# A change to a kernel

A Trainium2 kernel in Tile. Each change is traced through the code before it is run; then its result is given, and at the end why.

## The inputs

From the reference program:

~~~python
kernel_name = 'mk_xattn_seq_d1_seqx_r2_879c67'
_drawn_inputs = setup_inputs
def setup_inputs(seed: int=0):
    np.random.seed(seed)
    _w = jnp.asarray
    def _rec_inputs():
        import jax
        import jax.numpy as jnp
        _rk = jax.random.key(seed)
        x = 7.22e-05 + 1 * jax.random.normal(jax.random.fold_in(_rk, 1), (32, 256, 1024), jnp.float32)
        _lenS = 256 - jax.random.randint(jax.random.fold_in(_rk, 7), (32,), 0, max(1, 256 // 4) + 1, jnp.int32)
        _lenS2 = 256 - jax.random.randint(jax.random.fold_in(_rk, 8), (32,), 0, max(1, 256 // 4) + 1, jnp.int32)
        _ctx_2048P = jax.random.normal(jax.random.fold_in(_rk, 11), (32, 16, 1024), jnp.float32)
        _ctx_2048c = jax.random.dirichlet(jax.random.fold_in(_rk, 511), 0.3 * jnp.ones((16,), jnp.float32), (32, 256))
        _ctx_2048t = jnp.einsum('bsk,bkd->bsd', _ctx_2048c, _ctx_2048P)
        _ctx_2048t = _ctx_2048t * jax.lax.rsqrt(jnp.mean(jnp.square(_ctx_2048t)) + 1e-12) * 0.953939
        ctx_2048 = 4.13588e-05 + 0.999923 * (_ctx_2048t + 0.3 * jax.random.normal(jax.random.fold_in(_rk, 611), (32, 256, 1024), jnp.float32))
        return (x, ctx_2048)
    x, ctx_2048 = _rec_inputs()
    def _L0_xattn_setup():
        import jax, jax.numpy as jnp
        import numpy as np
        B, C, N = (8, 256, 1024)
        key = jax.random.key(seed)
        ks = jax.random.split(key, 7)
        s = 1.0 / np.sqrt(C)
        return {'x': jax.random.normal(ks[0], (B, C, N), dtype=jnp.float32), 'y': jax.random.normal(ks[1], (B, C, N), dtype=jnp.float32), 'w_qk': jax.random.normal(ks[2], (C, C), dtype=jnp.float32) * s, 'w_v': jax.random.normal(ks[3], (C, C), dtype=jnp.float32) * s, 'b_v': jax.random.normal(ks[4], (C,), dtype=jnp.float32) * s, 'w_t': jax.random.normal(ks[5], (C, C), dtype=jnp.float32) * s, 'b_t': jax.random.normal(ks[6], (C,), dtype=jnp.float32) * s}
    _L0_xattn_all = _L0_xattn_setup()
    _L0_xattn_in = {k: v for k, v in _L0_xattn_all.items() if k in ('w_qk', 'w_v', 'b_v', 'w_t', 'b_t')}
    del _L0_xattn_all
    return {'x': x, 'ctx_2048': ctx_2048, 'L0_xattn_w_qk': _L0_xattn_in['w_qk'], 'L0_xattn_w_v': _L0_xattn_in['w_v'], 'L0_xattn_b_v': _L0_xattn_in['b_v'], 'L0_xattn_w_t': _L0_xattn_in['w_t'], 'L0_xattn_b_t': _L0_xattn_in['b_t']}
def setup_inputs(seed=0):
    import zlib
    import numpy as np
    out = dict(_drawn_inputs(seed))
    spreads = {}
    factors = {}
    for name, (base, spread) in spreads.items():
        noise = np.random.default_rng([zlib.crc32(name.encode()), seed]).standard_normal(out[name].shape)
        drawn = base * np.exp(spread * noise) if base else spread * noise
        out[name] = jnp.asarray(drawn.astype(out[name].dtype))
    for name, factor in factors.items():
        out[name] = (out[name] * factor).astype(out[name].dtype)
    return out
~~~

## The kernel

This version passes the check below.

~~~python
from contextlib import ExitStack, nullcontext
import concourse.bass as bass
import concourse.tile as tile
from concourse import mybir
from concourse.bass import ts
from concourse.masks import make_identity
from concourse._compat import with_exitstack
F32 = mybir.dt.float32
AF = mybir.ActivationFunctionType
ALU = mybir.AluOpType
AX = mybir.AxisListType
@with_exitstack
def kernel_body(
    ctx: ExitStack,
    tc: tile.TileContext,
    x: bass.AP,
    y: bass.AP,
    w_qk: bass.AP,
    w_v: bass.AP,
    b_v: bass.AP,
    w_t: bass.AP,
    b_t: bass.AP,
    out: bass.AP,
):
    nc = tc.nc
    B, C, N = x.shape
    P = 128
    KC = C // P
    NT = N // P
    MB = 512
    MH = N // MB
    HT = NT // 2
    EPS = 1e-7
    G32 = 32
    NG = P // G32
    NB = N // G32
    BIG = 3.0e38
    const = ctx.enter_context(tc.tile_pool(name="const", bufs=1))
    xp = ctx.enter_context(tc.tile_pool(name="xp", bufs=2))
    yp = ctx.enter_context(tc.tile_pool(name="yp", bufs=1))
    ps_m = ctx.enter_context(tc.tile_pool(name="ps_m", bufs=8, space=bass.MemoryType.PSUM))
    class InOrder:
        def __init__(self, engine):
            self.engine = engine
            self.last = None
        def __getattr__(self, name):
            def call(*args, **kwargs):
                behind = nullcontext() if self.last is None else tc.issue_after(self.last.ins)
                with behind:
                    self.last = getattr(self.engine, name)(*args, **kwargs)
                return self.last
            return call
    pe, dve, act, pool = (InOrder(g) for g in (nc.tensor, nc.vector, nc.scalar, nc.gpsimd))
    def bank(name):
        return ps_m.tile([P, MB], F32, tag="m", name=name)
    loaded = {}
    def load(tag, b, pieces=1):
        from_, p = (x, xp) if tag == "x" else (y, yp)
        to = p.tile([P, KC, N], F32, tag=tag, name=f"{tag}_{b}")
        from_ = from_[b].rearrange("(k p) n -> p k n", p=P)
        W = KC // pieces
        for j in range(pieces):
            nc.sync.dma_start(to[:, ts(j, W)], from_[:, ts(j, W)])
        loaded[tag, b] = to
    def quarters(from_):
        return from_.rearrange("(k p) (h n) -> p k h n", p=P, h=MH)
    def corners(from_):
        q = quarters(from_)[:, 0, 0, :]
        return bass.AP(
            tensor=q.tensor, offset=q.offset, ap=[q.ap[0], [P * N + MB, 2], q.ap[-1]]
        )
    def accumulate(into, from_):
        return pool.dma_start(into, from_, accum_op=ALU.add)
    ep = ctx.enter_context(tc.tile_pool(name="ep", bufs=1))
    scratch = ep.tile([P, 3, HT, MB], F32, tag="et", name="scratch").rearrange(
        "p j t m -> p (j t) m"
    )
    def room(j):
        return scratch[:, j, : KC * C].rearrange("p (k c) -> p k c", k=KC)
    wqk, wv, wt = room(0), room(1), room(2)
    ident = scratch[:, 3, :P]
    bv = scratch[:, 4, :KC].rearrange("p (k o) -> p k o", o=1)
    bt = const.tile([P, KC, 1], F32, name="bt")
    nbt = const.tile([P, KC, 1], F32, name="nbt")
    uc = const.tile([P, 1, C], F32, name="uc")
    nc.sync.dma_start(wqk, w_qk.rearrange("(k p) c -> p k c", p=P))
    load("x", 0, KC)
    nc.sync.dma_start(wt, w_t.rearrange("(k p) c -> p k c", p=P))
    nc.sync.dma_start(bv, b_v.rearrange("(k p o) -> p k o", p=P, o=1))
    nc.sync.dma_start(wv, w_v.rearrange("(k p) c -> p k c", p=P))
    nc.sync.dma_start(bt, b_t.rearrange("(k p o) -> p k o", p=P, o=1))
    load("y", 0)
    zeros = const.tile([P, MB], F32, name="zeros")
    few = const.tile([P, P], F32, name="few")
    dve.memset(few, 0.0)
    dve.memset(zeros, 0.0)
    parts = const.tile([P, NB, NG + 1], F32, name="parts")
    dve.memset(parts[:, :, NG], EPS)
    idle = bank("idle")
    for _ in range(8):
        pe.matmul(idle[:, :P], few, few, start=True, stop=True)
    make_identity(nc, ident)
    def lefts(name, ps, sign=1.0):
        w = const.tile([P, KC, C], F32, name=name)
        for k in range(KC):
            act.mul(w[:, k, :], ps[k][:, :C], sign)
        sums = const.tile([P, 4, P], F32, name=f"{name}s")
        s1, s2, s3, s4 = (sums[:, j] for j in range(4))
        def stt(out_, block, factor, other, op):
            dve.scalar_tensor_tensor(out_, block, factor * sign, other, ALU.mult, op)
        p11, p12, p21 = ps[0][:, :P], ps[1][:, :P], ps[0][:, P:C]
        a11, a12, a21, a22 = w[:, 0, :P], w[:, 1, :P], w[:, 0, P:], w[:, 1, P:]
        stt(s1, p21, 1.0, a22, ALU.subtract)
        stt(s3, p11, 1.0, a21, ALU.subtract)
        stt(s2, p11, -1.0, s1, ALU.add)
        stt(s4, p12, 1.0, s2, ALU.add)
        return w, (a11, a12, s4, a22, s1, s2, s3)
    pg = [bank(f"pg_{i}") for i in range(KC)]
    for i in range(KC):
        for k in range(KC):
            pe.matmul(
                pg[i][:, :C], wqk[:, k, ts(i, P)], wqk[:, k, :], start=(k == 0), stop=(k == KC - 1)
            )
    _, g_left = lefts("g", pg, -1.0)
    def turned_weights():
        pt = [bank(f"pt_{i}") for i in range(KC)]
        for i in range(KC):
            for k in range(KC):
                pe.transpose(pt[i][:, ts(k, P)], wt[:, k, ts(i, P)], ident)
        return lefts("wtT", pt)
    def value_weights(wtT):
        pw = [bank(f"pw_{i}") for i in range(KC)]
        for i in range(KC):
            for k in range(KC):
                pe.matmul(
                    pw[i][:, :C], wv[:, k, ts(i, P)], wtT[:, k, :], start=(k == 0), stop=(k == KC - 1)
                )
        return lefts("wvtT", pw, -1.0)[1]
    bvb = scratch[:, 6, : KC * P].rearrange("p (k c) -> p k c", k=KC)
    def spread_bias():
        for k in range(KC):
            act.activation(bvb[:, k, :], few, AF.Identity, bias=bv[:, k, :], scale=1.0)
    def value_bias(wtT):
        pb = bank("pb")
        for k in range(KC):
            pe.matmul(
                pb[:, :C], bvb[:, k, :], wtT[:, k, :], start=(k == 0), stop=(k == KC - 1)
            )
        act.mul(uc[:, 0, :], pb[:, :C], -1.0)
        act.mul(nbt[:, :, 0], bt[:, :, 0], -1.0)
    up = ctx.enter_context(tc.tile_pool(name="up", bufs=2))
    one = ctx.enter_context(tc.tile_pool(name="one", bufs=1))
    cp = ctx.enter_context(tc.tile_pool(name="cp", bufs=2))
    sp = ctx.enter_context(tc.tile_pool(name="sp", bufs=4))
    def temp(tag, name):
        return cp.tile([P, MB], F32, tag=tag, name=name)
    def matmul(into, lhs, rhs, onto=False):
        pe.matmul(into, lhs, rhs, start=not onto, stop=True, skip_group_check=onto)
    def summed(tag, b):
        p = up if tag == "x" else one
        s = p.tile([P, 4, MB], F32, tag=f"{tag}s", name=f"{tag}s_{b}")
        t1, t3, t4, t2 = (s[:, j] for j in range(4))
        to = loaded[tag, b]
        b11, b12 = to[:, 0, ts(0, MB)], to[:, 0, ts(1, MB)]
        b21, b22 = to[:, 1, ts(0, MB)], to[:, 1, ts(1, MB)]
        if b == 0:
            pool.tensor_tensor(t1, b11, b12, ALU.add)
            pool.tensor_tensor(t2, b22, t1, ALU.add)
            pool.tensor_tensor(t3, b12, b22, ALU.add)
            pool.tensor_tensor(t4, b21, t2, ALU.add)
            steps = []
        else:
            from_ = (x if tag == "x" else y)[b]
            q = quarters(from_)
            nc.sync.dma_start(s[:, :2], q[:, 0, 1:2, :].to_broadcast([P, 2, MB]))
            nc.sync.dma_start(s[:, 2:], q[:, 1])
            steps = [
                lambda: accumulate(s[:, :2], corners(from_)),
                lambda: accumulate(s[:, 2:], s[:, 0:1].to_broadcast([P, 2, MB])),
                lambda: accumulate(t4, q[:, 1, 1]),
            ]
        return (b11, b21, b22, t4, t1, t2, t3), steps
    class Seven:
        def __init__(self, name, b):
            self.name = name
            self.b = b
        def bank(self, j):
            return bank(f"p{self.name}{j}_{self.b}")
        def kept(self, p, tag):
            s = temp(tag, f"{self.name}{tag}_{self.b}")
            act.copy(s, p)
            return s
        def p1(self):
            self.one = self.bank(1)
            self.product(self.one, 1)
            self.p1s = self.kept(self.one, "p1s")
        def p5(self):
            self.two = self.bank(5)
            self.product(self.two, 5)
            self.p5s = self.kept(self.two, "p5s")
        def p2(self):
            self.three = self.bank(2)
            self.product(self.three, 2)
        def p6(self):
            self.product(self.one, 6, True)
            self.w = self.kept(self.one, "w")
        def p3(self):
            self.product(self.two, 3, True)
        def p7(self):
            self.product(self.one, 7, True)
        def p4(self):
            self.product(self.one, 4, True)
        def c11(self):
            self.combine(0, 0, self.three, self.p1s, ALU.add)
        def c12(self):
            self.combine(0, 1, self.two, self.w, ALU.subtract)
        def c22(self):
            self.combine(1, 1, self.p5s, self.one, ALU.subtract)
    class Keys(Seven):
        def __init__(self, b, xr):
            super().__init__("g", b)
            self.xr = xr
            self.gx = one.tile([P, KC, N], F32, tag="gx", name=f"gx_{b}")
        def product(self, into, j, onto=False):
            matmul(into, g_left[j - 1], self.xr[j - 1], onto)
        def block(self, i, h):
            return self.gx[:, i, ts(h, MB)]
        def combine(self, i, h, in0, in1, op):
            dve.tensor_tensor(self.block(i, h), in0, in1, op)
        def c21(self):
            act.copy(self.block(1, 0), self.one)
        def factors(self):
            a11, a12, a21, a22 = (self.block(i, h) for h, i in ((0, 0), (0, 1), (1, 0), (1, 1)))
            gt = one.tile([P, 4, MB], F32, tag="gt", name=f"gt_{self.b}")
            s1, s2, s3, s4 = (gt[:, j] for j in range(4))
            pool.tensor_tensor(s1, a21, a22, ALU.subtract)
            pool.tensor_tensor(s2, s1, a11, ALU.subtract)
            steps = [
                lambda: pool.tensor_tensor(s4, s2, a12, ALU.add),
                lambda: pool.tensor_tensor(s3, a11, a21, ALU.subtract),
            ]
            return (a11, a12, s4, a22, s1, s2, s3), steps
    class Values(Seven):
        def __init__(self, b, xr):
            super().__init__("u", b)
            self.xr = xr
            self.ut = up.tile([P, NT, C], F32, tag="ut", name=f"ut_{b}")
        def product(self, into, j, onto=False):
            for t in range(HT):
                pe.matmul(
                    into[:, ts(t, P)],
                    self.xr[j - 1][:, ts(t, P)],
                    u_left[j - 1],
                    start=(t == 0 and not onto),
                    stop=(t == HT - 1),
                    skip_group_check=True,
                )
        def tiles(self, p):
            return p.rearrange("p (t c) -> p t c", t=HT)
        def block(self, i, h):
            return self.ut[:, h * HT : h * HT + HT, ts(i, P)]
        def combine(self, i, h, in0, in1, op):
            dve.tensor_tensor(self.block(i, h), self.tiles(in0), self.tiles(in1), op)
        def c21(self):
            act.copy(self.block(1, 0), self.tiles(self.one))
        def bias(self):
            accumulate(self.ut, uc.to_broadcast([P, NT, C]))
        def factors(self):
            us = up.tile([P, 4, HT, P], F32, tag="us", name=f"us_{self.b}")
            s1, s2, s3, s4 = (us[:, j] for j in range(4))
            a11, a12, a21, a22 = (self.block(i, h) for i in range(2) for h in range(2))
            steps = [
                lambda: pool.tensor_tensor(s1, a21, a22, ALU.add),
                lambda: pool.tensor_tensor(s2, s1, a11, ALU.subtract),
                lambda: pool.tensor_tensor(s3, a11, a21, ALU.subtract),
                lambda: pool.tensor_tensor(s4, a12, s2, ALU.subtract),
            ]
            return (a11, a12, s4, a22, s1, s2, s3), steps
    class Energy(Seven):
        def __init__(self, b, t, lhs, rhs):
            super().__init__("e", f"{b}_{t}")
            self.t = t
            self.lhs, self.rhs = lhs, rhs
            self.ends = {}
        def product(self, into, j, onto=False):
            matmul(into, self.rhs[j - 1][:, ts(self.t, P)], self.lhs[j - 1], onto)
        def combine(self, i, h, in0, in1, op):
            n = h * HT + self.t
            nm = sp.tile([P, 1], F32, tag=f"nm{i}", name=f"nm_{self.b}_{h}_{i}")
            dve.tensor_tensor_reduce(
                out=e[:, n, ts(i, MB)],
                in0=in0 if h == 0 else in1,
                in1=in1 if h == 0 else in0,
                scale=1.0,
                scalar=self.ends.get(h, BIG if h == 0 else -BIG),
                op0=op,
                op1=ALU.min if h == 0 else ALU.max,
                accum_out=nm,
            )
            if (i, h) == (1, 1):
                bias = sp.tile([P, 1], F32, tag="bias", name=f"bias_{self.b}")
                dve.tensor_scalar(bias, nm, -1.0, None, ALU.mult)
                nm = bias
            self.ends[h] = nm
        def c21(self):
            self.combine(1, 0, self.one, zeros, ALU.add)
        def exp(self, h):
            n = h * HT + self.t
            rs = sp.tile([P, 1], F32, tag="rs", name=f"rs_{self.b}_{h}")
            act.activation(
                e[:, n, :], e[:, n, :], AF.Exp, bias=self.ends[h], scale=2.0 * h - 1.0, accum_out=rs
            )
            self.rs = rs
        def scale(self, h):
            n = h * HT + self.t
            ri = sp.tile([P, 1], F32, tag=f"ri{n}", name=f"ri_{self.b}_{h}")
            dve.reciprocal(ri, self.rs)
            scales[n] = ri
        def share(self, h):
            n = h * HT + self.t
            self.scale(h)
            dve.scalar_tensor_tensor(acc, e[:, n, :], scales[n], acc, ALU.mult, ALU.add)
    class Attention(Seven):
        def __init__(self, b, xr, ur):
            super().__init__("o", b)
            self.xr, self.ur = xr, ur
            self.left = []
            et = ep.tile([P, 3, HT, MB], F32, tag="et", name=f"et_{b}")
            self.b11, self.b12 = e[:, :HT, ts(0, MB)], e[:, :HT, ts(1, MB)]
            self.b21, self.b22 = e[:, HT:, ts(0, MB)], e[:, HT:, ts(1, MB)]
            self.t1, self.t2, self.t4 = (et[:, j] for j in range(3))
            self.t3 = self.t1
            self.er = self.b11, self.b21, self.b22, self.t4, self.t1, self.t2, self.t3
        def normal(self, half, h, part=None):
            tiles = range(half * HT, half * HT + HT)
            for n in tiles if part is None else tiles[2 * part : 2 * part + 2]:
                cols = e[:, n, ts(h, MB)]
                dve.scalar_tensor_tensor(
                    cols, cols, scales[n], rc[:, ts(h, MB)], ALU.mult, ALU.mult
                )
        def mix(self, out_, in0, in1, op, part=None):
            for j in range(HT // 2) if part is None else (part,):
                two = ts(j, 2)
                dve.tensor_tensor(out_[:, two], in0[:, two], in1[:, two], op)
        def xpart(self, into, j, onto=False):
            pe.matmul(
                into, t_left[j - 1], self.xr[j - 1], start=not onto, stop=False, skip_group_check=True
            )
        def epart(self, into, j, tiles=range(HT)):
            for t in tiles:
                pe.matmul(
                    into,
                    self.ur[j - 1][:, t],
                    self.er[j - 1][:, t],
                    start=False,
                    stop=(t == HT - 1),
                    skip_group_check=True,
                )
        def biased(self, p, tag, bias):
            s = temp(tag, f"o{tag}_{self.b}")
            act.activation(s, p, AF.Identity, bias=bias, scale=1.0)
            return s
        def store(self, i, h, ot):
            nc.sync.dma_start(out[self.b, ts(i, P), ts(h, MB)], ot)
        def combine(self, i, h, in0, in1, op):
            z = temp("z", f"z_{self.b}_{i}_{h}")
            dve.tensor_tensor(z, in0, in1, op)
            self.left.append((i, h, z))
        def put(self):
            i, h, z = self.left.pop(0)
            xt = loaded["x", self.b]
            dve.scalar_tensor_tensor(z, z, 0.0, xt[:, i, ts(h, MB)], ALU.max, ALU.add)
            self.store(i, h, z)
        def c21(self):
            z = temp("z", f"z_{self.b}_1_0")
            act.activation(z, self.one, AF.Relu, bias=bt[:, 1, :], scale=1.0)
            dve.tensor_tensor(z, z, loaded["x", self.b][:, 1, ts(0, MB)], ALU.add)
            self.store(1, 0, z)
        def begin(self):
            self.one, self.two, self.three = self.bank(1), self.bank(5), self.bank(2)
            self.xpart(self.one, 1)
            self.xpart(self.two, 5)
            self.xpart(self.three, 2)
        def run(self, u, before=None):
            self.normal(0, 0)
            self.normal(1, 0)
            for j in range(HT // 2):
                self.normal(0, 1, j)
                self.mix(self.t1, self.b11, self.b12, ALU.add, j)
            if u:
                u.c22()
            if before:
                before.put()
                before.c21()
            self.normal(1, 1)
            self.mix(self.t2, self.t1, self.b22, ALU.subtract)
            self.epart(self.one, 1)
            self.p1s = self.biased(self.one, "p1s", bt[:, 0, :])
            self.epart(self.three, 2)
            self.epart(self.two, 5)
            self.p5s = self.biased(self.two, "p5s", bt[:, 1, :])
            self.xpart(self.one, 6, True)
            if u:
                u.p4()
                u.c21()
                u.c11()
                u.c12()
            self.c11()
            self.put()
            self.xpart(self.two, 3, True)
            self.epart(self.two, 3, (0, 1))
            self.epart(self.one, 6)
            self.w = self.biased(self.one, "w", nbt[:, 0, :])
            self.mix(self.t3, self.b12, self.b22, ALU.subtract)
            self.mix(self.t4, self.b21, self.t2, ALU.subtract)
            self.epart(self.two, 3, (2,))
            if u:
                self.epart(self.two, 3, (3,))
                self.c12()
        def end(self):
            self.xpart(self.one, 4, True)
            self.epart(self.one, 4)
        def finish(self):
            xb = temp("op1s", f"xb_{self.b}")
            act.activation(
                xb, loaded["x", self.b][:, 1, ts(0, MB)], AF.Identity, bias=bt[:, 1, :], scale=1.0
            )
            self.xpart(self.one, 7, True)
            self.epart(self.one, 7)
            self.epart(self.two, 3, (3,))
            self.c22()
            self.put()
            self.c12()
            self.put()
            self.end()
            z = temp("z", f"z_{self.b}_1_0")
            dve.scalar_tensor_tensor(z, self.one, nbt[:, 1, :], xb, ALU.max, ALU.add)
            self.store(1, 0, z)
    def columns(b):
        dve.tensor_reduce(
            parts[:, :, 0],
            acc.rearrange("p (j r) -> p j r", r=G32),
            AX.X,
            ALU.add,
            apply_transpose=True,
        )
    def moved(out_, in_):
        dve.tensor_reduce(out_, in_.unsqueeze(2), AX.X, ALU.add)
    def inverse(b):
        sc = one.tile([P, NB, 1], F32, tag="sc", name=f"sc_{b}")
        s = sc[:, :, 0]
        for a in range(1, NG):
            moved(parts[:G32, :, a], parts[ts(a, G32), :, 0])
        dve.tensor_reduce(s[:G32], parts[:G32], AX.X, ALU.add)
        dve.reciprocal(s[:G32], s[:G32])
        moved(s[G32 : 2 * G32], s[:G32])
        moved(s[2 * G32 :], s[: 2 * G32])
        rc = one.tile([P, NB, G32], F32, tag="rc", name=f"rc_{b}")
        dve.transpose(rc.rearrange("p j r -> p (j r)"), sc.to_broadcast([P, NB, G32]))
        return rc.rearrange("p j r -> p (j r)")
    scales = {}
    load("x", 1)
    xr, _ = summed("x", 0)
    g = Keys(0, xr)
    g.p1()
    g.p5()
    g.p2()
    g.c11()
    g.p6()
    wtT, t_left = turned_weights()
    spread_bias()
    g.p3()
    g.c12()
    g.p7()
    g.c22()
    u_left = value_weights(wtT)
    g.p4()
    g.c21()
    rhs, _ = summed("y", 0)
    lhs, gsteps = g.factors()
    for step in gsteps:
        step()
    gsteps = []
    xn, xsteps = summed("x", 1)
    xsteps[0]()
    u = Values(0, xr)
    u.p1()
    u.p5()
    value_bias(wtT)
    u.p2()
    u.c11()
    u.p6()
    u.p3()
    u.c12()
    u.p7()
    u.c22()
    before = None
    for b in range(B):
        more = b + 1 < B
        pair = []
        for t in range(HT):
            now = Energy(b, t, lhs, rhs)
            pair.append(now)
            now.p1()
            if t > 0:
                pair[t - 1].exp(1)
            now.p5()
            if t == 0:
                if b == 0:
                    u.p4()
                    u.c21()
                    u.bias()
                    xsteps[1]()
                    xsteps[2]()
                elif more:
                    before.end()
                    before.c21()
                    load("x", b + 1)
                e = ep.tile([P, NT, N], F32, tag="e", name=f"e_{b}")
                acc = one.tile([P, N], F32, tag="acc", name=f"acc_{b}")
                ur, usteps = u.factors()
                for step in usteps[:1] + gsteps + usteps[1:]:
                    step()
            if t > 1:
                pair[t - 2].share(0)
            if t == 0:
                now.p6()
            now.p2()
            now.c11()
            if t == 1:
                pair[0].scale(1)
            if t > 1:
                pair[t - 1].share(1)
            if t > 0:
                now.p6()
            if t == 1:
                act.activation(acc, e[:, HT, :], AF.Copy, scale=scales[HT])
            if t > 0:
                pair[t - 1].p4()
                pair[t - 1].c21()
                pair[t - 1].exp(0)
            now.p3()
            now.c12()
            now.p7()
            now.c22()
            if more and b > 0:
                if t == 0:
                    xn, xsteps = summed("x", b + 1)
                else:
                    xsteps[t - 1]()
        last = pair[-1]
        if more:
            g = Keys(b + 1, xn)
            g.p1()
        last.exp(1)
        if more:
            g.p5()
        else:
            before.xpart(before.one, 7, True)
        pair[2].share(0)
        last.p4()
        last.c21()
        last.share(1)
        if more:
            load("y", b + 1)
            rhs, ysteps = summed("y", b + 1)
            g.p6()
        else:
            before.epart(before.one, 7)
        last.exp(0)
        if more:
            g.p2()
            g.c11()
            g.p3()
        else:
            now = Attention(b, xr, ur)
            now.begin()
        last.share(0)
        columns(b)
        if more:
            g.p7()
            g.c12()
            g.c22()
            un = Values(b + 1, xn)
            un.p1()
            un.p5()
            un.p2()
            un.p6()
        else:
            before.c22()
        rc = inverse(b)
        if more:
            un.p3()
            g.p4()
            g.c21()
            un.p7()
            lhs, gsteps = g.factors()
        if more:
            now = Attention(b, xr, ur)
            now.begin()
            ysteps[0]()
            now.run(un)
            if b + 2 < B:
                now.xpart(now.one, 7, True)
                now.epart(now.one, 7)
                now.c22()
                now.put()
            now.put()
            ysteps[1]()
            un.bias()
            ysteps[2]()
            before = now
            xr, u = xn, un
        else:
            before.end()
            now.run(None, before)
            now.finish()
_INS = [
    "x", "ctx_2048", "L0_xattn_w_qk", "L0_xattn_w_v", "L0_xattn_b_v", "L0_xattn_w_t", "L0_xattn_b_t",
]
_OUTS = [((32, 256, 1024), "float32")]
def kernel(**inputs):
    import numpy as _np
    import concourse.bacc as _bacc
    import concourse.tile as _tile
    from concourse import mybir as _mybir
    from concourse.bass_utils import run_bass_kernel_spmd as _run
    nc = _bacc.Bacc("TRN2", target_bir_lowering=False, num_devices=1)
    arrays, args = {}, []
    for name in _INS:
        a = _np.ascontiguousarray(inputs[name])
        arrays[f"in_{name}_dram"] = a
        args.append(nc.dram_tensor(f"in_{name}_dram", a.shape, _mybir.dt.from_np(a.dtype), kind="ExternalInput").ap())
    for i, (shape, dtype) in enumerate(_OUTS):
        dt = _mybir.dt.from_np(_np.dtype(dtype))
        args.append(nc.dram_tensor(f"out_{i}_dram", shape, dt, kind="ExternalOutput").ap())
    with _tile.TileContext(nc) as tc:
        kernel_body(tc, *args)
    r = _run(nc, [arrays], core_ids=[0])
    got = tuple(r.results[0][f"out_{i}_dram"] for i in range(len(_OUTS)))
    return got[0]
~~~

## The check

Each version is built for the chip and then run in the instruction-level simulator with its race detector on. The run must end, and the outputs must be finite and agree with the reference within bounds. A version can fail by a data race, a semaphore race, a deadlock, NaN or inf, wrong values, a read of memory that it has not written, or a refusal by the build. The simulator fills memory that was never written with NaN and refuses most reads of bytes that still belong to an earlier tile. Tile gives a tile its slot at its first write; tiles of one tag take their slots in the order in which the code first writes them, while other ready work may be reordered; a deadlock over slots is found when the kernel is built.

## Change 1, to the kernel above

~~~diff
--- before.py
+++ after.py
@@ -82,7 +82,8 @@
     bv = scratch[:, 4, :KC].rearrange("p (k o) -> p k o", o=1)
     bt = const.tile([P, KC, 1], F32, name="bt")
     nbt = const.tile([P, KC, 1], F32, name="nbt")
-    uc = const.tile([P, 1, C], F32, name="uc")
+    bu = const.tile([P, KC, 1], F32, name="bu")
+    nbu = const.tile([P, KC, 1], F32, name="nbu")
     nc.sync.dma_start(wqk, w_qk.rearrange("(k p) c -> p k c", p=P))
     load("x", 0, KC)
     nc.sync.dma_start(wt, w_t.rearrange("(k p) c -> p k c", p=P))
@@ -94,6 +95,7 @@
     few = const.tile([P, P], F32, name="few")
     dve.memset(few, 0.0)
     dve.memset(zeros, 0.0)
+    behind = const.tile([P, 1], F32, name="behind")
     parts = const.tile([P, NB, NG + 1], F32, name="parts")
     dve.memset(parts[:, :, NG], EPS)
     idle = bank("idle")
@@ -136,17 +138,19 @@
                     pw[i][:, :C], wv[:, k, ts(i, P)], wtT[:, k, :], start=(k == 0), stop=(k == KC - 1)
                 )
         return lefts("wvtT", pw, -1.0)[1]
-    bvb = scratch[:, 6, : KC * P].rearrange("p (k c) -> p k c", k=KC)
-    def spread_bias():
-        for k in range(KC):
-            act.activation(bvb[:, k, :], few, AF.Identity, bias=bv[:, k, :], scale=1.0)
     def value_bias(wtT):
         pb = bank("pb")
-        for k in range(KC):
-            pe.matmul(
-                pb[:, :C], bvb[:, k, :], wtT[:, k, :], start=(k == 0), stop=(k == KC - 1)
-            )
-        act.mul(uc[:, 0, :], pb[:, :C], -1.0)
+        for i in range(KC):
+            for k in range(KC):
+                pe.matmul(
+                    pb[:, i : i + 1],
+                    wtT[:, k, ts(i, P)],
+                    bv[:, k, :],
+                    start=(k == 0),
+                    stop=(k == KC - 1),
+                )
+        act.mul(nbu[:, :, 0], pb[:, :KC], 1.0)
+        act.mul(bu[:, :, 0], pb[:, :KC], -1.0)
         act.mul(nbt[:, :, 0], bt[:, :, 0], -1.0)
     up = ctx.enter_context(tc.tile_pool(name="up", bufs=2))
     one = ctx.enter_context(tc.tile_pool(name="one", bufs=1))
@@ -244,29 +248,35 @@
         def __init__(self, b, xr):
             super().__init__("u", b)
             self.xr = xr
-            self.ut = up.tile([P, NT, C], F32, tag="ut", name=f"ut_{b}")
+            self.ut = up.tile([P, KC, MH, MB], F32, tag="ut", name=f"ut_{b}")
         def product(self, into, j, onto=False):
-            for t in range(HT):
-                pe.matmul(
-                    into[:, ts(t, P)],
-                    self.xr[j - 1][:, ts(t, P)],
-                    u_left[j - 1],
-                    start=(t == 0 and not onto),
-                    stop=(t == HT - 1),
-                    skip_group_check=True,
-                )
-        def tiles(self, p):
-            return p.rearrange("p (t c) -> p t c", t=HT)
+            matmul(into, u_left[j - 1], self.xr[j - 1], onto)
+        def bias(self, tag):
+            return {"p1s": bu[:, 0, :], "w": nbu[:, 0, :], "p5s": bu[:, 1, :]}[tag]
+        def kept(self, p, tag):
+            s = temp(tag, f"u{tag}_{self.b}")
+            act.activation(s, p, AF.Identity, bias=self.bias(tag), scale=1.0)
+            return s
         def block(self, i, h):
-            return self.ut[:, h * HT : h * HT + HT, ts(i, P)]
+            return self.ut[:, i, h]
         def combine(self, i, h, in0, in1, op):
-            dve.tensor_tensor(self.block(i, h), self.tiles(in0), self.tiles(in1), op)
+            dve.tensor_tensor(self.block(i, h), in0, in1, op)
         def c21(self):
-            act.copy(self.block(1, 0), self.tiles(self.one))
-        def bias(self):
-            accumulate(self.ut, uc.to_broadcast([P, NT, C]))
+            act.activation(self.block(1, 0), self.one, AF.Identity, bias=bu[:, 1, :], scale=1.0)
+        def turn(self):
+            turned = one.tile([P, KC * MH, NG, P], F32, tag="turned", name=f"turned_{self.b}")
+            for i in range(KC):
+                for h in range(MH):
+                    dve.transpose(
+                        turned[:, i * MH + h].rearrange("p g (c t) -> p g t c", t=HT),
+                        self.block(i, h).rearrange("p (g k t) -> p g t k", g=NG, t=HT),
+                    )
+            to = self.ut.rearrange("p i h (a c) -> p (i h) a c", a=NG)
+            for a in range(NG):
+                for g in range(NG):
+                    nc.sync.dma_start(to[ts(g, G32), :, a, :], turned[ts(a, G32), :, g, :])
         def factors(self):
-            us = up.tile([P, 4, HT, P], F32, tag="us", name=f"us_{self.b}")
+            us = up.tile([P, 4, MB], F32, tag="us", name=f"us_{self.b}")
             s1, s2, s3, s4 = (us[:, j] for j in range(4))
             a11, a12, a21, a22 = (self.block(i, h) for i in range(2) for h in range(2))
             steps = [
@@ -275,7 +285,10 @@
                 lambda: pool.tensor_tensor(s3, a11, a21, ALU.subtract),
                 lambda: pool.tensor_tensor(s4, a12, s2, ALU.subtract),
             ]
-            return (a11, a12, s4, a22, s1, s2, s3), steps
+            return [
+                f.rearrange("p (c t) -> p t c", t=HT)
+                for f in (a11, a12, s4, a22, s1, s2, s3)
+            ], steps
     class Energy(Seven):
         def __init__(self, b, t, lhs, rhs):
             super().__init__("e", f"{b}_{t}")
@@ -283,7 +296,8 @@
             self.lhs, self.rhs = lhs, rhs
             self.ends = {}
         def product(self, into, j, onto=False):
-            matmul(into, self.rhs[j - 1][:, ts(self.t, P)], self.lhs[j - 1], onto)
+            queries = self.rhs[j - 1].rearrange("p (k t) -> p t k", t=HT)[:, self.t]
+            matmul(into, queries, self.lhs[j - 1], onto)
         def combine(self, i, h, in0, in1, op):
             n = h * HT + self.t
             nm = sp.tile([P, 1], F32, tag=f"nm{i}", name=f"nm_{self.b}_{h}_{i}")
@@ -417,6 +431,7 @@
             if u:
                 self.epart(self.two, 3, (3,))
                 self.c12()
+                u.turn()
         def end(self):
             self.xpart(self.one, 4, True)
             self.epart(self.one, 4)
@@ -468,7 +483,6 @@
     g.c11()
     g.p6()
     wtT, t_left = turned_weights()
-    spread_bias()
     g.p3()
     g.c12()
     g.p7()
@@ -509,7 +523,7 @@
                 if b == 0:
                     u.p4()
                     u.c21()
-                    u.bias()
+                    u.turn()
                     xsteps[1]()
                     xsteps[2]()
                 elif more:
@@ -519,7 +533,9 @@
                 e = ep.tile([P, NT, N], F32, tag="e", name=f"e_{b}")
                 acc = one.tile([P, N], F32, tag="acc", name=f"acc_{b}")
                 ur, usteps = u.factors()
-                for step in usteps[:1] + gsteps + usteps[1:]:
+                if before is not None:
+                    pool.tensor_copy(behind, before.t4[:, HT - 1, :1])
+                for step in gsteps + usteps:
                     step()
             if t > 1:
                 pair[t - 2].share(0)
@@ -607,7 +623,6 @@
                 now.put()
             now.put()
             ysteps[1]()
-            un.bias()
             ysteps[2]()
             before = now
             xr, u = xn, un
~~~

### Trace

1. Hunks in order.
- Const tiles: `uc` goes; `bu` and `nbu` [P,2,1] come in.
- `behind` [P,1] is added in `const`.
- `spread_bias` and `bvb` go. `value_bias` now writes columns 0 and 1 of bank `pb`, then `nbu`, `bu` and `nbt`.
- `Values`: `ut` becomes [P,2,2,512]. Products are channel-major, `kept` and `c21` add a bias from `bu`/`nbu`, and the accumulating `bias()` is replaced by a lookup. `turn` adds a tile `turned` [P,4,4,128] in `one`, four DVE transposes and 16 DMAs.
- `Values.factors`: `us` is [P,4,512], and the results are viewed as "p t c".
- `Energy.product`: stationary columns are taken with step 4.
- `Attention.run` calls `u.turn()`. The `spread_bias()` call is removed. `u.bias()` becomes `u.turn()` at b = 0.
- At t = 0 there is a Pool copy into `behind` and a new step order. `un.bias()` is removed.

2. Space, in bytes per partition, taking tiles as padded to 32 bytes.
- `xp` 16384, `yp` 8192.
- `const`: five small tiles 160, `zeros` 2048, `few` 512, `parts` 640, three weights 6144, three sums 6144, together 15648.
- `ep` 24576 + 32768 = 57344.
- `up` 2 × 24576 = 49152.
- `one`: `ys`, `gx`, `gt` and `turned` 32768, `acc` 4096, `sc` 128, `rc` 4096, together 41088.
- `cp` 5 × 2 × 2048 = 20480.
- `sp` 12 tags × 4 × 32 = 1536.
- The sum is 209824. The Trainium skill's SBUF page gives 224 KiB active less 16 KiB of descriptor scratch, or about 208 KiB. The sum fits with about 3,000 to spare.

3. `value_bias` matmuls. For i = 0, `wtT[:, 0, 0:128]` is [128,128] and `bv[:, 0, :]` is [128,1], into `pb[:, 0:1]` with start; k = 1 adds. For i = 1, start clears the bank's bits but keeps the data, so column 0, already finished, survives. The output is sum over c' of wtT[c', 128i+p]·bv[c'], the old vector laid down partitions. `bv` sits in `scratch`, whose tag `et` is next written by `Attention(0)`, later. The operands are legal.

4. Bias signs. `bu` = −pb, as `uc` was.
- c11: three + p1s carries +bu0.
- c12: two − (w + nbu0) gives +bu0.
- c22: (p5 + bu1) − one gives +bu1.
- c21: +bu1.
Each block receives the same bias that the DMA accumulate gave.

5. Is the bias written before the first `kept`? The driver lines, which no hunk changes, are `u = Values(0, xr)`, `u.p1()`, `u.p5()`, `value_bias(wtT)`, `u.p2()`. Inside `u.p1()`, `self.p1s = self.kept(self.one, "p1s")` now reaches `act.activation(s, p, AF.Identity, bias=self.bias(tag), scale=1.0)` with `bu[:, 0, :]`. `u.p5()` does the same with `bu[:, 1, :]`. The only writer is `act.mul(bu[:, :, 0], pb[:, :KC], -1.0)`, inside the `value_bias` call that follows both.

6. Could reordering rescue that read? `act` is an `InOrder` object: each call is issued behind the previous Activation instruction through `tc.issue_after(self.last.ins)`. So the order is p1s activation, p5s activation, then the three `act.mul`. Dependencies follow the traced order as well, so the later write is ordered after the read and cannot feed it. `bu` has no memset and no DMA. In the old code `kept` was a plain `act.copy`, and the bias entered only at `u.bias()`, after `value_bias`; the old call position was harmless for that reason. The read meets bytes that nothing has written, on every schedule. The simulator fills such memory with NaN.

7. The layout of `turn`. Within half h, n = 128g + 4k + t. Transposing 32×32 blocks gives turned[32a+k, ih, g, 4c+t] = U[32a+c, 128g+4k+t]. The DMA moves `turned[ts(a, G32), :, g, :]` to `to[ts(g, G32), :, a, :]`, so ut[32g+k, ih, 128a+4c+t] holds channel 32a+c at n = 4(32g+k)+t. For g = a = 0, k = 1, t = 2: partition 1, n = 6. For g = a = 3, k = 31, t = 3: partition 127, n = 511. `Energy.product` takes column 4p + t for partition p of tile t, which matches. "p (c t) -> p t c" gives channel-ordered stationary columns with step 4, which `epart` reads.

8. Overwriting `ut` by those DMAs. The transposes read `ut` before the DMAs write it, and both are tracked tile accesses, so Tile's semaphores order them. `turned` has one slot, and its next first write is a whole batch later. All 16 (a,g) pairs cover `ut`.

9. `behind`. At b = 0 `before` is None, so it is skipped. At b = 1 it reads `before.t4[:, 3, :1]`, written by `mix` in `run` of batch 0, while slot `et` still belongs to that batch. Pool reads and writes SBUF only.

10. DVE transpose operands are [P,4,4,32] fp32 on both sides, with three free dims each. The printed lines already pass a three-dim broadcast input to this call. The Trainium skill does not say whether the builder accepts this strided output, so that stays a small risk.

11. Ranking. The layout, bias algebra, space and slot order hold. The certain fault is met first, in batch 0's value setup: `u.p1()` reads `bu[:, 0, :]` before `value_bias` has written it. The forecast is a failure by a read of never-written memory. NaN in the values would be its consequence, and a build-time complaint about a tile read before its first write is the less likely form.

Verdict before the run: it reads memory that it has not written, or goes out of bounds (chance of passing: 3 in 100).

### Result

The version read memory that it had not written, or went out of bounds.

~~~text
RuntimeError: Attempt to read data for sbuf tensor bu_73 (id: 9) accessed memory that's uninitialized
~~~

## Trying a fix

Step 5 found this fault, and step 6 showed that no reordering cures it: tensor `bu_73` is the `bu` that `u.p1()` and `u.p5()` read before `value_bias(wtT)` writes it. The repair has to put that call ahead of `u.p1()`; its inputs `wtT`, `bv` and `bt` already exist there.

~~~diff
--- before.py
+++ after.py
@@ -499,7 +499,7 @@
     xsteps[0]()
     u = Values(0, xr)
+    value_bias(wtT)
     u.p1()
     u.p5()
-    value_bias(wtT)
     u.p2()
     u.c11()
~~~

The three `act.mul` calls now precede both `kept` activations in traced order and on the Activation queue, so `bu` and `nbu` are written before every read. Space is unchanged, and `pb` needs one of eight banks that is released after two reads. The first run stopped early, so the strided transposes in `turn`, its sixteen DMAs and the second start in `pb` are still unproven in simulation. Their index arithmetic holds, which makes a pass likely. Chance of passing: 80 in 100.

The patched version passed the check.

The run confirms that `bu` and `nbu` are written before their reads, and that the strided transposes, the 16 DMAs of `turn` and the second start in `pb` hold in the simulator as one whole; the patched version was not run on a chip. The patch cures the fault and keeps every part of the change. It changes only the order: the `pb` matmuls now stand ahead of those of `u.p1()` and `u.p5()` in TensorE's queue, and the three `act.mul` calls ahead of the two `kept` activations in ScalarE's.

## Why change 1 failed

The rule, that a bias tile must be written before the first instruction that takes it, follows from the code and the message. In the kernel before the change `kept` was `act.copy`, and `uc` was first read in `u.bias()`, after `value_bias`. A chip would be harmed too (not run): ScalarE's queue is strict FIFO by the Trainium skill's page on TensorE, so leftover SBUF bytes would enter batch 0's `p1s` and `p5s`.

The trace in hindsight. The forecast before the first run was right, and by the real cause; steps 5 and 6 decided it. Step 8 is false where it says of `turned` that "its next first write is a whole batch later": `u.turn()` at b = 0, t = 0 is followed by `now.run(un)` in the same trip b = 0. Tile's tracking still orders the slot. The space total recounts to 209824 bytes, about 3,000 under the limit of about 208 KiB. The patched version keeps the strided transposes, `behind`, the stepped operands and the pool sizes, so the doubt in step 10, which rested on a guess about the builder, is settled for the build and the simulator; a chip was not run.

To carry over. When a change moves a bias from a late separate add into the activations that evacuate each product, check that the call writing the bias tile stands before the first such activation, including in the setup before the loop.
